# Start-up and teardown of the phases: range semaphore clears, input streaming issued inside the first routing block, zero padding cleared on GpSimd

A Trainium2 kernel in raw Bass, reviewed for correctness before it was run.

## The reference

~~~python
import numpy as np
import jax
import jax.numpy as jnp
def _softmax(x, axis=-1):
    return jax.nn.softmax(x, axis=axis)
def _gelu(x):
    return jax.nn.gelu(x, approximate=True)
def _silu(x):
    return jax.nn.silu(x)
def _sigmoid(x):
    return jax.nn.sigmoid(x)
def _layernorm(x, axis=-1, eps=1e-05):
    m = jnp.mean(x, axis=axis, keepdims=True)
    v = jnp.var(x, axis=axis, keepdims=True)
    return (x - m) / jnp.sqrt(v + eps)
def _scatter_add(tgt, idx, src, axis=0):
    return tgt.at[idx].add(src)
def _segment_sum(src, seg, n):
    return jax.ops.segment_sum(src, seg, n)
kernel_name = 'mk_macaron_d2_jaxref_r8_58c84e'
def setup_inputs(seed: int=0):
    np.random.seed(seed)
    _w = jnp.asarray
    def _L0_attn_setup():
        import jax, jax.numpy as jnp
        import numpy as np
        ALPHA = 0.99
        EMBED_DIM = 128
        SEQ_LEN = 256
        BATCH = 4
        key = jax.random.key(seed)
        k1, k2, k3 = jax.random.split(key, 3)
        x = jax.random.normal(k1, (BATCH, SEQ_LEN, EMBED_DIM), dtype=jnp.float32)
        scale = 1.0 / np.sqrt(EMBED_DIM)
        W_qkv = jax.random.uniform(k2, (3 * EMBED_DIM, EMBED_DIM), dtype=jnp.float32, minval=-scale, maxval=scale)
        b_qkv = jax.random.uniform(k3, (3 * EMBED_DIM,), dtype=jnp.float32, minval=-scale, maxval=scale)
        return {'x': x, 'W_qkv': W_qkv, 'b_qkv': b_qkv}
    _L0_attn_in = _L0_attn_setup()
    def _L0_ffn_setup():
        import jax, jax.numpy as jnp
        import numpy as np
        D_MODEL = 128
        D_FF = 512
        N_EXPERTS = 8
        TOP_K = 2
        LN_EPS = 1e-06
        def _moe(x, router_w, w1, b1, w2, b2, gamma, beta):
            B, S, D = x.shape
            x_flat = x.reshape(-1, D)
            N = x_flat.shape[0]
            logits = x_flat @ router_w
            gate_vals, gate_idx = jax.lax.top_k(logits, TOP_K)
            gate_w = jax.nn.softmax(gate_vals, axis=-1)
            gates = jnp.zeros_like(logits).at[jnp.arange(N)[:, None], gate_idx].set(gate_w)
            h = jax.nn.gelu(jnp.einsum('nd,edf->enf', x_flat, w1) + b1[:, None, :], approximate=False)
            out = jnp.einsum('enf,efd->end', h, w2) + b2[:, None, :]
            res = x_flat[None, :, :] + out
            mu = jnp.mean(res, axis=-1, keepdims=True)
            var = jnp.mean(jnp.square(res - mu), axis=-1, keepdims=True)
            normed = (res - mu) * jax.lax.rsqrt(var + LN_EPS)
            expert_out = normed * gamma[:, None, :] + beta[:, None, :]
            y = jnp.einsum('end,ne->nd', expert_out, gates)
            return y.reshape(B, S, D)
        key = jax.random.key(seed)
        ks = jax.random.split(key, 8)
        x = jax.random.normal(ks[0], (2, 256, D_MODEL), dtype=jnp.float32)
        router_w = jax.random.normal(ks[1], (D_MODEL, N_EXPERTS), dtype=jnp.float32) * 0.02
        w1 = jax.random.normal(ks[2], (N_EXPERTS, D_MODEL, D_FF), dtype=jnp.float32) * 0.02
        b1 = jnp.zeros((N_EXPERTS, D_FF), dtype=jnp.float32)
        w2 = jax.random.normal(ks[3], (N_EXPERTS, D_FF, D_MODEL), dtype=jnp.float32) * 0.02
        b2 = jnp.zeros((N_EXPERTS, D_MODEL), dtype=jnp.float32)
        gamma = jnp.ones((N_EXPERTS, D_MODEL), dtype=jnp.float32)
        beta = jnp.zeros((N_EXPERTS, D_MODEL), dtype=jnp.float32)
        return {'x': x, 'router_w': router_w, 'w1': w1, 'b1': b1, 'w2': w2, 'b2': b2, 'gamma': gamma, 'beta': beta}
    _L0_ffn_in = _L0_ffn_setup()
    def _L1_attn_setup():
        import jax, jax.numpy as jnp
        import numpy as np
        import math
        D_MODEL = 128
        N_HEADS = 16
        D_KV = 64
        INNER = N_HEADS * D_KV
        NUM_BUCKETS = 32
        MAX_DISTANCE = 128
        def _relative_position_bucket(relative_position, bidirectional=True, num_buckets=NUM_BUCKETS, max_distance=MAX_DISTANCE):
            relative_buckets = jnp.zeros_like(relative_position)
            if bidirectional:
                num_buckets //= 2
                relative_buckets = relative_buckets + (relative_position > 0).astype(jnp.int32) * num_buckets
                relative_position = jnp.abs(relative_position)
            else:
                relative_position = -jnp.minimum(relative_position, jnp.zeros_like(relative_position))
            max_exact = num_buckets // 2
            is_small = relative_position < max_exact
            rp_large = max_exact + (jnp.log(relative_position.astype(jnp.float32) / max_exact) / math.log(max_distance / max_exact) * (num_buckets - max_exact)).astype(jnp.int32)
            rp_large = jnp.minimum(rp_large, num_buckets - 1)
            return relative_buckets + jnp.where(is_small, relative_position, rp_large)
        def compute_bias(rel_bias_table, q_len, k_len):
            context = jnp.arange(q_len, dtype=jnp.int32)[:, None]
            memory = jnp.arange(k_len, dtype=jnp.int32)[None, :]
            buckets = _relative_position_bucket(memory - context, bidirectional=True)
            values = rel_bias_table[buckets]
            return jnp.transpose(values, (2, 0, 1))[None]
        key = jax.random.key(seed)
        ks = jax.random.split(key, 6)
        B, S = (2, 256)
        scale = 0.02
        return {'hidden_states': jax.random.normal(ks[0], (B, S, D_MODEL), jnp.float32), 'w_q': jax.random.normal(ks[1], (D_MODEL, INNER), jnp.float32) * scale, 'w_k': jax.random.normal(ks[2], (D_MODEL, INNER), jnp.float32) * scale, 'w_v': jax.random.normal(ks[3], (D_MODEL, INNER), jnp.float32) * scale, 'w_o': jax.random.normal(ks[4], (INNER, D_MODEL), jnp.float32) * scale, 'rel_bias_table': jax.random.normal(ks[5], (NUM_BUCKETS, N_HEADS), jnp.float32) * scale}
    _L1_attn_in = _L1_attn_setup()
    def _L1_ffn_setup():
        import jax, jax.numpy as jnp
        import numpy as np
        BLOCK = 16
        _GRID = jnp.array([0.0, 0.5, 1.0, 1.5, 2.0, 3.0, 4.0, 6.0], dtype=jnp.float32)
        _MID = jnp.array([0.25, 0.75, 1.25, 1.75, 2.5, 3.5, 5.0], dtype=jnp.float32)
        def fp4_quant_dequant(x):
            shape = x.shape
            xb = x.reshape(shape[:-1] + (shape[-1] // BLOCK, BLOCK))
            scale = jnp.max(jnp.abs(xb), axis=-1, keepdims=True) / 6.0
            scale = jnp.maximum(scale, jnp.float32(1e-12))
            xn = xb / scale
            idx = jnp.searchsorted(_MID, jnp.abs(xn))
            q = _GRID[idx] * jnp.sign(xn) * scale
            return q.reshape(shape)
        def fp4_linear(x, w):
            xq = fp4_quant_dequant(x)
            wq = fp4_quant_dequant(w)
            return jnp.einsum('bsk,nk->bsn', xq, wq)
        key = jax.random.key(seed)
        k1, k2, k3, k4 = jax.random.split(key, 4)
        H, I = (128, 352)
        x = jax.random.normal(k1, (4, 512, H), dtype=jnp.float32)
        w_gate = jax.random.normal(k2, (I, H), dtype=jnp.float32) * 0.02
        w_up = jax.random.normal(k3, (I, H), dtype=jnp.float32) * 0.02
        w_down = jax.random.normal(k4, (H, I), dtype=jnp.float32) * 0.02
        return {'x': x, 'w_gate': w_gate, 'w_up': w_up, 'w_down': w_down}
    _L1_ffn_in = _L1_ffn_setup()
    _d = {'L0_attn_x': _L0_attn_in['x'], 'L0_attn_W_qkv': _L0_attn_in['W_qkv'], 'L0_attn_b_qkv': _L0_attn_in['b_qkv'], 'L0_ffn_router_w': _L0_ffn_in['router_w'], 'L0_ffn_w1': _L0_ffn_in['w1'], 'L0_ffn_b1': _L0_ffn_in['b1'], 'L0_ffn_w2': _L0_ffn_in['w2'], 'L0_ffn_b2': _L0_ffn_in['b2'], 'L0_ffn_gamma': _L0_ffn_in['gamma'], 'L0_ffn_beta': _L0_ffn_in['beta'], 'L1_attn_w_q': _L1_attn_in['w_q'], 'L1_attn_w_k': _L1_attn_in['w_k'], 'L1_attn_w_v': _L1_attn_in['w_v'], 'L1_attn_w_o': _L1_attn_in['w_o'], 'L1_attn_rel_bias_table': _L1_attn_in['rel_bias_table'], 'L1_ffn_w_gate': _L1_ffn_in['w_gate'], 'L1_ffn_w_up': _L1_ffn_in['w_up'], 'L1_ffn_w_down': _L1_ffn_in['w_down']}
    _x0 = _d['L0_attn_x']
    _d['L0_attn_x'] = jax.random.normal(jax.random.fold_in(jax.random.key(seed), 1), (32, 256, 128), dtype=_x0.dtype)
    del _x0
    return _d
def reference(L0_attn_x, L0_attn_W_qkv, L0_attn_b_qkv, L0_ffn_router_w, L0_ffn_w1, L0_ffn_b1, L0_ffn_w2, L0_ffn_b2, L0_ffn_gamma, L0_ffn_beta, L1_attn_w_q, L1_attn_w_k, L1_attn_w_v, L1_attn_w_o, L1_attn_rel_bias_table, L1_ffn_w_gate, L1_ffn_w_up, L1_ffn_w_down):
    def _L0_attn_ref(x, W_qkv, b_qkv):
        import jax, jax.numpy as jnp
        import numpy as np
        ALPHA = 0.99
        EMBED_DIM = 128
        SEQ_LEN = 256
        BATCH = 4
        bs, sl, d = x.shape
        qkv = x @ W_qkv.T + b_qkv
        q, k, v = jnp.split(qkv, 3, axis=-1)
        idx = jnp.arange(sl)
        diff = (idx[:, None] - idx[None, :]).astype(jnp.float32)
        M = jnp.where(idx[:, None] >= idx[None, :], ALPHA ** diff, 0.0)
        dim_sqrt = jnp.float32(np.sqrt(d))
        scores = jnp.einsum('bqd,bkd->bqk', q, k) / dim_sqrt * M
        out = scores @ v
        return out
    def _L0_ffn_ref(x, router_w, w1, b1, w2, b2, gamma, beta):
        import jax, jax.numpy as jnp
        import numpy as np
        D_MODEL = 128
        D_FF = 512
        N_EXPERTS = 8
        TOP_K = 2
        LN_EPS = 1e-06
        def _moe(x, router_w, w1, b1, w2, b2, gamma, beta):
            B, S, D = x.shape
            x_flat = x.reshape(-1, D)
            N = x_flat.shape[0]
            logits = x_flat @ router_w
            gate_vals, gate_idx = jax.lax.top_k(logits, TOP_K)
            gate_w = jax.nn.softmax(gate_vals, axis=-1)
            gates = jnp.zeros_like(logits).at[jnp.arange(N)[:, None], gate_idx].set(gate_w)
            h = jax.nn.gelu(jnp.einsum('nd,edf->enf', x_flat, w1) + b1[:, None, :], approximate=False)
            out = jnp.einsum('enf,efd->end', h, w2) + b2[:, None, :]
            res = x_flat[None, :, :] + out
            mu = jnp.mean(res, axis=-1, keepdims=True)
            var = jnp.mean(jnp.square(res - mu), axis=-1, keepdims=True)
            normed = (res - mu) * jax.lax.rsqrt(var + LN_EPS)
            expert_out = normed * gamma[:, None, :] + beta[:, None, :]
            y = jnp.einsum('end,ne->nd', expert_out, gates)
            return y.reshape(B, S, D)
        return _moe(x, router_w, w1, b1, w2, b2, gamma, beta)
    def _L1_attn_ref(hidden_states, w_q, w_k, w_v, w_o, rel_bias_table):
        import jax, jax.numpy as jnp
        import numpy as np
        import math
        D_MODEL = 128
        N_HEADS = 16
        D_KV = 64
        INNER = N_HEADS * D_KV
        NUM_BUCKETS = 32
        MAX_DISTANCE = 128
        def _relative_position_bucket(relative_position, bidirectional=True, num_buckets=NUM_BUCKETS, max_distance=MAX_DISTANCE):
            relative_buckets = jnp.zeros_like(relative_position)
            if bidirectional:
                num_buckets //= 2
                relative_buckets = relative_buckets + (relative_position > 0).astype(jnp.int32) * num_buckets
                relative_position = jnp.abs(relative_position)
            else:
                relative_position = -jnp.minimum(relative_position, jnp.zeros_like(relative_position))
            max_exact = num_buckets // 2
            is_small = relative_position < max_exact
            rp_large = max_exact + (jnp.log(relative_position.astype(jnp.float32) / max_exact) / math.log(max_distance / max_exact) * (num_buckets - max_exact)).astype(jnp.int32)
            rp_large = jnp.minimum(rp_large, num_buckets - 1)
            return relative_buckets + jnp.where(is_small, relative_position, rp_large)
        def compute_bias(rel_bias_table, q_len, k_len):
            context = jnp.arange(q_len, dtype=jnp.int32)[:, None]
            memory = jnp.arange(k_len, dtype=jnp.int32)[None, :]
            buckets = _relative_position_bucket(memory - context, bidirectional=True)
            values = rel_bias_table[buckets]
            return jnp.transpose(values, (2, 0, 1))[None]
        B, S, _ = hidden_states.shape
        def shape(x):
            return jnp.transpose(x.reshape(B, S, N_HEADS, D_KV), (0, 2, 1, 3))
        q = shape(hidden_states @ w_q)
        k = shape(hidden_states @ w_k)
        v = shape(hidden_states @ w_v)
        scores = jnp.einsum('bhqd,bhkd->bhqk', q, k)
        position_bias = compute_bias(rel_bias_table, S, S)
        scores = scores + position_bias
        attn = jax.nn.softmax(scores.astype(jnp.float32), axis=-1).astype(scores.dtype)
        ctx = jnp.einsum('bhqk,bhkd->bhqd', attn, v)
        ctx = jnp.transpose(ctx, (0, 2, 1, 3)).reshape(B, S, INNER)
        return ctx @ w_o
    def _L1_ffn_ref(x, w_gate, w_up, w_down):
        import jax, jax.numpy as jnp
        import numpy as np
        BLOCK = 16
        _GRID = jnp.array([0.0, 0.5, 1.0, 1.5, 2.0, 3.0, 4.0, 6.0], dtype=jnp.float32)
        _MID = jnp.array([0.25, 0.75, 1.25, 1.75, 2.5, 3.5, 5.0], dtype=jnp.float32)
        def fp4_quant_dequant(x):
            shape = x.shape
            xb = x.reshape(shape[:-1] + (shape[-1] // BLOCK, BLOCK))
            scale = jnp.max(jnp.abs(xb), axis=-1, keepdims=True) / 6.0
            scale = jnp.maximum(scale, jnp.float32(1e-12))
            xn = xb / scale
            idx = jnp.searchsorted(_MID, jnp.abs(xn))
            q = _GRID[idx] * jnp.sign(xn) * scale
            return q.reshape(shape)
        def fp4_linear(x, w):
            xq = fp4_quant_dequant(x)
            wq = fp4_quant_dequant(w)
            return jnp.einsum('bsk,nk->bsn', xq, wq)
        gate = fp4_linear(x, w_gate)
        y = fp4_linear(x, w_up)
        h = jax.nn.silu(gate) * y
        return fp4_linear(h, w_down)
    x = L0_attn_x
    x = x + 0.5 * _L0_ffn_ref(_layernorm(x, axis=-1), L0_ffn_router_w, L0_ffn_w1, L0_ffn_b1, L0_ffn_w2, L0_ffn_b2, L0_ffn_gamma, L0_ffn_beta)
    x = x + _L0_attn_ref(_layernorm(x, axis=-1), L0_attn_W_qkv, L0_attn_b_qkv)
    x = x + 0.5 * _L0_ffn_ref(_layernorm(x, axis=-1), L0_ffn_router_w, L0_ffn_w1, L0_ffn_b1, L0_ffn_w2, L0_ffn_b2, L0_ffn_gamma, L0_ffn_beta)
    x = x + 0.5 * _L1_ffn_ref(_layernorm(x, axis=-1), L1_ffn_w_gate, L1_ffn_w_up, L1_ffn_w_down)
    x = x + _L1_attn_ref(_layernorm(x, axis=-1), L1_attn_w_q, L1_attn_w_k, L1_attn_w_v, L1_attn_w_o, L1_attn_rel_bias_table)
    x = x + 0.5 * _L1_ffn_ref(_layernorm(x, axis=-1), L1_ffn_w_gate, L1_ffn_w_up, L1_ffn_w_down)
    return x
_drawn_inputs = setup_inputs
def setup_inputs(seed=0):
    import zlib
    import numpy as np
    out = dict(_drawn_inputs(seed))
    spreads = {'L0_ffn_b1': (0.0, 0.8),
     'L0_ffn_b2': (0.0, 0.1),
     'L0_ffn_gamma': (1.0, 0.2),
     'L0_ffn_beta': (0.0, 0.1)}
    factors = {'L0_ffn_w1': 2.891,
     'L1_attn_w_q': 8.0,
     'L1_attn_w_k': 8.0,
     'L1_attn_w_v': 8.0,
     'L1_attn_w_o': 8.0,
     'L1_attn_rel_bias_table': 8.0,
     'L1_ffn_w_gate': 8.0,
     'L1_ffn_w_up': 8.0,
     'L1_ffn_w_down': 8.0}
    for name, (base, spread) in spreads.items():
        noise = np.random.default_rng([zlib.crc32(name.encode()), seed]).standard_normal(out[name].shape)
        drawn = base * np.exp(spread * noise) if base else spread * noise
        out[name] = jnp.asarray(drawn.astype(out[name].dtype))
    for name, factor in factors.items():
        out[name] = (out[name] * factor).astype(out[name].dtype)
    return out
~~~

## The kernel before

This version passed the check below.

Parts that the change does not touch are left out, as marked.

~~~python
from contextlib import ExitStack
import numpy as np
import concourse.bass as bass
import concourse.mybir as mybir
F32 = mybir.dt.float32
F16 = mybir.dt.float16
I32 = mybir.dt.int32
U32 = mybir.dt.uint32
ALU = mybir.AluOpType
ACT = mybir.ActivationFunctionType
AX = mybir.AxisListType
P = 128
D = 128
SEQ = 256
BATCH = 32
TOKENS = BATCH * SEQ
TILES = TOKENS // P
GT = 4
GROUPS = TILES // GT
GN = GT * P
SEQ_TILES = SEQ // P
GROUP_SEQS = GN // SEQ
ALPHA = 0.99
RSQRT_MAGIC = float(0x5F3759DF)
NEWTON_STEPS = 3
class Memory:
    def __init__(self, nc, stack, prefix, clears=True):
        self.nc, self.stack, self.prefix = nc, stack, prefix
        self.sems = []
        if clears:
            stack.callback(self.clear)
    def clear(self):
        if self.sems:
            with self.nc.Block() as block:
                @block.sync
                def _(sp):
                    for sem in self.sems:
                        sp.sem_clear(sem)
    def sb(self, name, shape, dtype=F32):
        return self.stack.enter_context(self.nc.sbuf_tensor(self.prefix + name, shape, dtype))
    def ps(self, name, shape, dtype=F32):
        return self.stack.enter_context(self.nc.psum_tensor(self.prefix + name, shape, dtype))
    def sem(self, name):
        self.sems.append(self.stack.enter_context(self.nc.semaphore(self.prefix + name)))
        return self.sems[-1]
class Chain:
    def __init__(self, eng, sem):
        self.eng, self.sem, self.n = eng, sem, 0
    def restart(self):
        self.eng.sem_clear(self.sem)
        self.n = 0
    def link(self, ins):
        self.n += 1
        ins.then_inc(self.sem, 1)
        self.eng.wait_ge(self.sem, self.n)
def rsqrt_guess(v, chain, y, var, t):
    chain.link(v.tensor_scalar(t.bitcast(I32), var.bitcast(I32), 1, None, ALU.logical_shift_right))
    chain.link(v.tensor_scalar(y.bitcast(I32), t.bitcast(I32), -1.0, RSQRT_MAGIC, ALU.mult, ALU.add))
def newton_step(v, chain, y, var, t):
    chain.link(v.scalar_tensor_tensor(t, y, 1.0, y, ALU.mult, ALU.mult))
    chain.link(v.scalar_tensor_tensor(t, t, -0.5, var, ALU.mult, ALU.mult))
    chain.link(v.scalar_tensor_tensor(y, t, 1.5, y, ALU.add, ALU.mult))
def rsqrt(v, chain, y, var, t):
    rsqrt_guess(v, chain, y, var, t)
    for _ in range(NEWTON_STEPS):
        newton_step(v, chain, y, var, t)
class LayerNorm:
    def __init__(self, mem, rows, eps):
        self.rows, self.eps = rows, eps
        self.stats = mem.sb("ln_stats", [P, rows, 6])
        self.mv = mem.sb("ln_mean_var", [P, rows, 2])
# ... lines 72 to 74 left out
    PARTS = 2 + NEWTON_STEPS
# ... lines 76 to 99 left out
def loop_groups(eng, first, last, body):
    if last > first:
        with eng.Fori(first, last) as i:
            body(i)
def there(i, n):
# ... lines 105 to 111 left out
def decay_attention(nc, name, x_res, ident, wqkv_dram, bqk_dram, bv_dram, decay_dram, combine):
    with ExitStack() as stack:
        m = Memory(nc, stack, name)
        wqkv = m.sb("wqkv", [P, 3 * D])
# ... lines 116 to 143 left out
        o_free = m.sem("o_free")
        block = stack.enter_context(nc.Block())
        @block.sync
        def _(sp):
            sp.dma_start(wqkv[:], wqkv_dram).then_inc(loaded, 16)
# ... lines 149 to 277 left out
EXPERTS = 8
D_FF = 512
CHUNKS = D_FF // P
TOP_K = 2
EXPERT_Z_SCALE = 2.0 ** 8
W1_SCALE = 2.0 ** 6
BLOCK_TILES = 2
BLOCK_ROWS = BLOCK_TILES * P
REGION = TOKENS + BLOCK_ROWS
ROW = D + 1
STEP = 8
STEPS = TILES // STEP
SET = 2
SET_TILES = SET * BLOCK_TILES
SETS = -(-(TOKENS * TOP_K // BLOCK_ROWS + EXPERTS - 1) // (2 * SET)) * 2
BLOCKS = SETS * SET
EMPTY_BLOCKS = BLOCKS - TOKENS * TOP_K // BLOCK_ROWS
EMPTY_START = EXPERTS * REGION
SPARE_TILES = (EXPERTS + EMPTY_BLOCKS) * BLOCK_TILES
SCATTERS = 16 * STEP * TOP_K
RING = 4
EXPERTS_AHEAD = 2
def sparse_buffers(nc):
    return (nc.dram_tensor("rows_by_expert", (EMPTY_START + EMPTY_BLOCKS * BLOCK_ROWS, ROW), F32, kind="Internal").ap(),
            nc.dram_tensor("results_by_token", (TOP_K * TOKENS + SPARE_TILES * P, D), F32, kind="Internal").ap())
def moe(nc, name, x_res, ident, a, dram_rows, dram_results, routes, top, stream):
    with ExitStack() as stack:
        m = Memory(nc, stack, name)
        w = {key: m.sb(key, shape, dtype) for key, shape, dtype in (
# ... lines 307 to 315 left out
        scattered, returned = ([top.sem(f"{name}{key}{b}") for b in range(2)] for key in ("scattered", "returned"))
        route_tokens(nc, name + "r_", x_res, ident, a, w, dram_rows, scattered, stream)
        run_experts(nc, name + "e_", ident, w, dram_rows, dram_results, returned)
        return Combine(x_res, routes, dram_results)
def route_tokens(nc, name, x_res, ident, a, w, dram_rows, scattered, stream):
    with ExitStack() as stack:
# ... lines 322 to 329 left out
        ones = m.sb("ones", [P, P], F16)
        zeros = m.sb("zeros", [P, SPARE_TILES, ROW])
        slots_f32 = m.sb("slots_f32", [P, TILES * TOP_K + SPARE_TILES])
        slots = m.sb("slots", [P, TILES * TOP_K + SPARE_TILES], U32)
# ... lines 334 to 337 left out
        top_at = m.sb("top_at", [P, STEP, 8], U32)
        top_id = m.sb("top_id", [P, STEP, TOP_K])
        spread = m.sb("spread", [P, TILES])
        tanh = m.sb("tanh", [P, TILES])
        hot = m.sb("hot", [P, TILES, TOP_K, EXPERTS])
        both = m.sb("both", [P, STEP, EXPERTS], F16)
        taken = m.sb("taken", [P, EXPERTS])
        free = m.sb("free", [P, STEP, EXPERTS])
        picked = m.sb("picked", [P, STEP, TOP_K, EXPERTS])
        row = m.sb("row", [P, TILES, TOP_K])
        target = [m.sb(f"target{b}", [P, STEP, TOP_K], U32) for b in range(2)]
        tail = m.sb("tail", [1, EXPERTS], I32)
        ln = LayerNorm(m, STEP, 1e-5)
        shift = m.sb("shift", [P, STEP])
        count = m.sb("count", [P, EXPERTS])
        count_int = m.sb("count_int", [P, EXPERTS], I32)
        blocks = m.sb("blocks", [P, EXPERTS])
        first_block = m.sb("first_block", [P, EXPERTS + 1])
        offset = m.sb("offset", [P, EXPERTS + 1])
        rise = m.sb("rise", [P, EXPERTS + 1])
        reached = m.sb("reached", [1, BLOCKS, EXPERTS + 1])
        of_block = m.sb("of_block", [1, 2, BLOCKS])
        slot_of = slots[:, 0:TILES * TOP_K].rearrange("p (t k) -> p t k", k=TOP_K)
        t_ps = [m.ps(f"t_ps{b}", [P, GN]) for b in range(2)]
        r_ps = m.ps("r_ps", [P, STEP, EXPERTS])
        f_ps = m.ps("f_ps", [P, STEP, EXPERTS])
        n_ps = m.ps("n_ps", [P, EXPERTS])
        loaded, link = m.sem("loaded"), m.sem("link")
        stats_ready, z_ready, z_turned, zT_ready = m.sem("stats_ready"), m.sem("z_ready"), m.sem("z_turned"), m.sem("zT_ready")
        logits_done, both_ready, counted = m.sem("logits_done"), m.sem("both_ready"), m.sem("counted")
        target_ready, tail_ready = m.sem("target_ready"), m.sem("tail_ready")
        spread_ready, tanh_ready, w1_ready, padded = m.sem("spread_ready"), m.sem("tanh_ready"), m.sem("w1_ready"), m.sem("padded")
        carried = m.sem("carried")
        before_ready, z_doubled = m.sem("before_ready"), m.sem("z_doubled")
        weights_loaded = m.sem("weights_loaded")
        block = stack.enter_context(nc.Block())
        FIRST_LOADS = 16 * 6
        def step_pairs(eng, pair, behind_first=None):
            pair(0)
            if behind_first:
                behind_first()
            loop_groups(eng, 1, STEPS // 2 - 1, pair)
            pair(STEPS // 2 - 1)
        def behind(j, s, n):
            return not isinstance(j, int) or 0 <= 2 * j + s + n < STEPS
        @block.sync
        def _(sp):
            sp.dma_start(router[:], a["router"]).then_inc(loaded, 16)
            sp.dma_start(expert_ids[:], a["expert_ids"].partition_broadcast(P)).then_inc(loaded, 16)
            sp.dma_start(region_start[:], a["region_start"].partition_broadcast(P)).then_inc(loaded, 16)
            sp.dma_start(before_f32[:], a["before"]).then_inc(loaded, 16)
            sp.dma_start(block_ids[:], a["block_ids"]).then_inc(loaded, 16)
            sp.dma_start(slots_f32[:], a["slots"]).then_inc(loaded, 16)
            sp.dma_start(w1[:], a["w1"]).then_inc(weights_loaded, 16)
            sp.dma_start(w["w2"][:], a["w2"]).then_inc(weights_loaded, 16)
            sp.dma_start(w["b1"][:], a["b1"]).then_inc(weights_loaded, 16)
            for key in ("affine", "b2"):
                sp.dma_start(w[key][:], a[key].partition_broadcast(P)).then_inc(weights_loaded, 16)
            sp.wait_ge(weights_loaded, 16 * 5)
            sp.wait_ge(tail_ready, 1)
            for e in range(EXPERTS):
                at = sp.value_load(tail[0:1, e:e + 1], min_val=0, max_val=EXPERTS * REGION - BLOCK_ROWS)
                sp.dma_start(dram_rows[bass.ds(at, BLOCK_ROWS), :].rearrange("(t p) d -> p t d", p=P),
                             zeros[:, e * BLOCK_TILES:(e + 1) * BLOCK_TILES, :]).then_inc(padded, 16)
            sp.dma_start(dram_rows[EMPTY_START:EMPTY_START + EMPTY_BLOCKS * BLOCK_ROWS, :].rearrange("(t p) d -> p t d", p=P),
                         zeros[:, EXPERTS * BLOCK_TILES:SPARE_TILES, :]).then_inc(padded, 16)
            sp.wait_ge(padded, 16 * (EXPERTS + 1))
        @block.vector
        def _(v):
            chain = Chain(v, link)
            def statistics(i, first):
                if stream and isinstance(i, int) and i % 2 == 0 and i // 2 < STREAM_PARTS:
                    stream.wait_part(v, i // 2)
                ln.statistics_part(v, chain, lambda r: x_res[:, i * STEP + r, :], 0)
                if not first:
                    v.wait_ge(z_ready, i)
                ln.statistics(v, chain, None, first_part=1)
                v.scalar_tensor_tensor(shift[:], ln.mv[:, :, 0], -1.0, ln.rstd[:], ALU.mult, ALU.mult).then_inc(stats_ready, 1)
            def choose(j, s):
                i = j * 2 + s
                tiles = bass.ds(i * STEP, STEP)
                v.wait_ge(logits_done, i + 1)
                chain.link(v.tensor_copy(logits[:], r_ps[:]))
                for r in range(STEP):
                    ins = v.max(top[:, r, :], logits[:, r, :])
                chain.link(ins)
                for r in range(STEP):
# ... lines 425 to 444 left out
            def pair(j):
                chain.restart()
                if stream and not isinstance(j, int):
                    for n in range(STREAM_PARTS):
                        stream.wait_part(v, n)
                for s in range(2):
                    if behind(j, s, 1):
                        statistics(j * 2 + s + 1, False)
                    choose(j, s)
            def keep_low_w1():
                for e in range(EXPERTS):
                    v.wait_ge(w1_ready, 2 * e + 1)
                    v.scalar_tensor_tensor(w["w1_low"][:, e, :, :], w1[:, e, :, :], W1_SCALE, w["w1_high"][:, e, :, :],
                                           ALU.mult, ALU.subtract).then_inc(w1_ready, 1)
            def tables():
                chain.link(v.tensor_tensor(count[:], taken[:], region_start[:], ALU.subtract))
                chain.link(v.tensor_scalar(count_int[:], count[:], float(BLOCK_ROWS - 1), None, ALU.add))
                chain.link(v.tensor_scalar(count_int[:], count_int[:], BLOCK_ROWS.bit_length() - 1, None, ALU.logical_shift_right))
                chain.link(v.tensor_copy(blocks[:], count_int[:]))
                for e in range(EXPERTS):
                    chain.link(v.tensor_tensor(first_block[:, e + 1:e + 2], first_block[:, e:e + 1], blocks[:, e:e + 1], ALU.add))
                v.memset(offset[:, EXPERTS:EXPERTS + 1], float(EMPTY_START - (BLOCKS - EMPTY_BLOCKS) * BLOCK_ROWS))
                chain.link(v.scalar_tensor_tensor(offset[:, 0:EXPERTS], first_block[:, 0:EXPERTS], -float(BLOCK_ROWS), region_start[:],
                                                  ALU.mult, ALU.add))
                v.tensor_copy(rise[:, 0:1], offset[:, 0:1])
                chain.link(v.tensor_tensor(rise[:, 1:EXPERTS + 1], offset[:, 1:EXPERTS + 1], offset[:, 0:EXPERTS], ALU.subtract))
                chain.link(v.tensor_tensor(reached[:], block_ids[:].unsqueeze(2).to_broadcast([1, BLOCKS, EXPERTS + 1]),
                                           first_block[0:1, :].unsqueeze(1).to_broadcast([1, BLOCKS, EXPERTS + 1]), ALU.is_ge))
                chain.link(v.tensor_reduce(of_block[:, 0, :], reached[:], AX.X, ALU.add))
                chain.link(v.tensor_scalar(w["expert_of"][:, EXPERTS_AHEAD:], of_block[:, 0, :], -1.0, float(EXPERTS - 1), ALU.add, ALU.min))
                chain.link(v.tensor_tensor(reached[:], reached[:], rise[0:1, :].unsqueeze(1).to_broadcast([1, BLOCKS, EXPERTS + 1]),
                                           ALU.mult))
                chain.link(v.tensor_reduce(of_block[:, 1, :], reached[:], AX.X, ALU.add))
                chain.link(v.scalar_tensor_tensor(w["row_of"][:], block_ids[:], float(BLOCK_ROWS), of_block[:, 1, :], ALU.mult, ALU.add))
            chain.restart()
            v.memset(ones[:], 1.0)
            v.memset(zeros[:], 0.0)
            chain.link(v.memset(first_block[:], 0.0))
            statistics(0, True)
            v.wait_ge(loaded, FIRST_LOADS)
            chain.link(v.tensor_copy(slots[:], slots_f32[:]))
            v.tensor_copy(zeros[:, :, D:ROW].bitcast(U32), slots[:, TILES * TOP_K:TILES * TOP_K + SPARE_TILES].unsqueeze(2))
            v.tensor_copy(before[:], before_f32[:]).then_inc(before_ready, 1)
            chain.link(v.tensor_copy(taken[:], region_start[:]))
            step_pairs(v, pair, keep_low_w1)
            v.tensor_copy(tail[:], taken[0:1, :]).then_inc(tail_ready, 1)
            tables()
            v.wait_ge(tanh_ready, 1)
            v.tensor_scalar(w["gate"][:, 0, :], tanh[:], -0.25, 0.25, ALU.mult, ALU.add)
            chain.link(v.tensor_scalar(w["gate"][:, 1, :], tanh[:], 0.25, 0.25, ALU.mult, ALU.add))
        @block.scalar
        def _(act):
            def normalise(j, s):
                i = j * 2 + s
                act.wait_ge(stats_ready, i + 1)
                if behind(j, s, -2):
                    act.wait_ge(scattered[s], j * SCATTERS)
                for r in range(STEP):
                    ins = act.activation(z[s][:, r:r + 1, 0, 0:D], x_res[:, bass.ds(i * STEP + r, 1), :], ACT.Identity,
                                         bias=shift[:, r:r + 1], scale=ln.rstd[:, r:r + 1])
                ins.then_inc(z_ready, 1)
            def second_copy(s):
                act.activation(z[s][:, :, 1, 0:D], z[s][:, :, 0, 0:D], ACT.Copy).then_inc(z_doubled, 1)
            def turned(i):
                for half in range(2):
                    act.wait_ge(z_turned, i * 2 + (half + 1))
                    act.activation(zT[:, half * GN:(half + 1) * GN], t_ps[half][:], ACT.Copy).then_inc(zT_ready, 1)
            def pair(j):
                for s in range(2):
                    normalise(j, s)
                    turned(j * 2 + s)
                    second_copy(s)
            act.preload_act_table_set("gelu_and_others")
            def keep_high_w1():
                act.wait_ge(weights_loaded, 16 * 5)
# ... lines 520 to 527 left out
        def _(pe):
# ... lines 529 to 537 left out
                    for r in range(half * GT, (half + 1) * GT):
                        ins = pe.matmul(r_ps[:, r, :], zT[:, r * P:(r + 1) * P], router[:], start=True, stop=True)
                ins.then_inc(logits_done, 1)
            def count_before(i):
                pe.wait_ge(both_ready, i + 1)
                for r in range(STEP):
                    for q in range(r):
                        pe.matmul(f_ps[:, r, :], ones[:], both[:, q, :], start=(q == 0), stop=False)
                    pe.matmul(f_ps[:, r, :], before[:], both[:, r, :], start=(r == 0), stop=True)
                for r in range(STEP):
                    ins = pe.matmul(n_ps[:], ones[:], both[:, r, :], start=(r == 0), stop=(r == STEP - 1))
                ins.then_inc(counted, 1)
            def pair(j):
                for s in range(2):
                    turn_and_route(j, s)
                    count_before(j * 2 + s)
            if stream:
                stream.wait_ident(pe)
            pe.wait_ge(loaded, FIRST_LOADS)
            pe.wait_ge(before_ready, 1)
            step_pairs(pe, pair)
        @block.gpsimd
        def _(pool):
            def pair(j):
                for s in range(2):
                    pool.wait_ge(target_ready, j * 2 + (s + 1))
                    pool.sem_inc(carried, 1)
                    pool.wait_ge(z_doubled, j * 2 + (s + 1))
                    pool.sem_inc(carried, 1)
                    for r in range(STEP):
                        for k in range(TOP_K):
                            pool.indirect_dma_start(dram_rows, bass.IndirectOffsetOnAxis(ap=target[s][:, r, k:k + 1], axis=0),
                                                    z[s][:, r, k, :], None).then_inc(scattered[s], 16)
            step_pairs(pool, pair)
            pool.wait_ge(scattered[0], STEPS // 2 * SCATTERS)
            pool.wait_ge(scattered[1], STEPS // 2 * SCATTERS)
def run_experts(nc, name, ident, w, dram_rows, dram_results, returned):
    with ExitStack() as stack:
        m = Memory(nc, stack, name)
        z = [m.sb(f"z{b}", [P, SET_TILES, ROW]) for b in range(RING)]
        slot = [m.sb(f"slot{b}", [P, SET_TILES], U32) for b in range(RING)]
        z_b2 = [m.sb(f"z_b2{b}", [P, SET_TILES, D]) for b in range(RING)]
        affine = [m.sb(f"affine{b}", [P, SET, 2, D]) for b in range(RING)]
        b2 = [m.sb(f"b2{b}", [P, SET, D]) for b in range(RING)]
        zT_high = [m.sb(f"zT_high{b}", [P, SET, BLOCK_ROWS], F16) for b in range(2)]
        zT_low = [m.sb(f"zT_low{b}", [P, SET, BLOCK_ROWS], F16) for b in range(2)]
        hT = m.sb("hT", [P, SET, CHUNKS, BLOCK_ROWS])
        res = [m.sb(f"res{b}", [P, SET_TILES, D]) for b in range(2)]
        scaled = [m.sb(f"scaled{b}", [P, SET_TILES, D]) for b in range(2)]
        result = [m.sb(f"result{b}", [P, SET_TILES, D]) for b in range(2)]
        ln = LayerNorm(m, 2 * SET_TILES, 1e-6)
        t_ps = [m.ps(f"t_ps{b}", [P, BLOCK_ROWS]) for b in range(SET)]
        h_ps = [m.ps(f"h_ps{b}", [P, 2, BLOCK_ROWS]) for b in range(CHUNKS // 2)]
        o_ps = [m.ps(f"o_ps{b}", [P, SET_TILES, D]) for b in range(2)]
        link, z_turned, high_ready, low_ready = m.sem("link"), m.sem("z_turned"), m.sem("high_ready"), m.sem("low_ready")
        z_loaded = [m.sem(f"z_loaded{b}") for b in range(RING)]
        b2_loaded = [m.sem(f"b2_loaded{b}") for b in range(RING)]
        affine_loaded = [m.sem(f"affine_loaded{b}") for b in range(RING)]
        h_done, h_ready, o_done, o_free = m.sem("h_done"), m.sem("h_ready"), m.sem("o_done"), m.sem("o_free")
        slot_ready, zb_ready, result_ready = m.sem("slot_ready"), m.sem("zb_ready"), m.sem("result_ready")
        carried = m.sem("carried")
        block = stack.enter_context(nc.Block())
        HALVES = CHUNKS // 2
        SET_LOADS = 16 * SET
        SET_RETURNS = 16 * SET_TILES
        GAMMA, BETA = range(2)
        def set_rings(eng, ring, unrolled=1):
# ... lines 605 to 622 left out
        def tiles(b):
            return slice(b * BLOCK_TILES, (b + 1) * BLOCK_TILES)
        @block.sync
        def _(sp):
            def load_rows(n, q):
                starts = load_values(w["row_of"][0:1, bass.ds(n * SET, SET)], mybir.EngineType.SP,
                                     EMPTY_START + EMPTY_BLOCKS * BLOCK_ROWS - BLOCK_ROWS)
                for b, at in enumerate(starts):
                    sp.dma_start(z[q][:, tiles(b), :], dram_rows[bass.ds(at, BLOCK_ROWS), :].rearrange("(t p) d -> p t d", p=P))\
                        .then_inc(z_loaded[q], 16)
            def load_b2(n, q):
                for b, e in enumerate(experts(mybir.EngineType.SP, n, 1)):
                    sp.dma_start(b2[q][:, b, :], w["b2"][:, bass.ds(e, 1), :].rearrange("p e d -> p (e d)")).then_inc(b2_loaded[q], 16)
            def load_affine(n, q):
                for b, e in enumerate(experts(mybir.EngineType.SP, n, 1)):
                    sp.dma_start(affine[q][:, b, :, :], w["affine"][:, bass.ds(e, 1), :, :].rearrange("p e a d -> p (e a) d"))\
                        .then_inc(affine_loaded[q], 16)
# ... lines 640 to 852 left out
class Combine:
    HALVES = 2
    HALF = GT // HALVES
    def __init__(self, x_res, routes, dram_results):
        self.x_res, self.gate = x_res, routes["gate"]
        self.results = dram_results[0:TOP_K * TOKENS, :].rearrange("(n p) d -> p n d", p=P)
# ... lines 859 to 911 left out
INNER = 352
INNER_CHUNKS = [(c, min(P, INNER - c)) for c in range(0, INNER, P)]
CHUNK_COUNT = len(INNER_CHUNKS)
PAD = CHUNK_COUNT * P - INNER
FP4_MAX = 6.0
EXPONENT = 0x7F800000
ROUND = 1.5 * 2.0 ** 22
JUST_UNDER_1 = 1.0 - 2.0 ** -23
STEP_SCALE = 2.0 ** 22
FP4_FLOOR = 1e-12
PAIR = 2
class Fp4:
    def __init__(self, mem, name, width):
        self.width, self.blocks = width, width // FP4_BLOCK
        self.peak = mem.sb(name + "_peak", [P, self.blocks])
# ... lines 927 to 959 left out
class Fp4Stream:
    def __init__(self, mem, name, width, peak):
        self.width, self.blocks, self.peak = width, width // FP4_BLOCK, peak
        self.raised = mem.sb(name + "_raised", [P, self.blocks])
# ... lines 964 to 998 left out
class Fp4Weights:
    HALVES = 2 * CHUNK_COUNT * P
    LOADS = 16 * (2 * CHUNK_COUNT + 1)
    def __init__(self, m, w_up_gate, w_down, ident, a):
        self.w_up_gate, self.w_down, self.ident, self.a = w_up_gate, w_down, ident, a
        self.rows = m.sb("rows", [P, self.HALVES + INNER])
# ... lines 1005 to 1008 left out
    def load(self, sp):
        sp.wait_ge(self.zeroed, 1)
        for n, w in enumerate((self.a["w_gate"], self.a["w_up"])):
            for c, (at, rows_here) in enumerate(INNER_CHUNKS):
                col = (n * CHUNK_COUNT + c) * P
                sp.dma_start(self.rows[0:rows_here, col:col + P], w[at:at + rows_here, :]).then_inc(self.loaded, 16)
# ... lines 1015 to 1023 left out
    def turn(self, pe):
        pe.wait_ge(self.quantised, 1)
        for n in range(2):
# ... lines 1027 to 1029 left out
            ins.then_inc(self.turned, 1)
        for c, (at, size) in enumerate(INNER_CHUNKS):
            ins = pe.transpose(self.t_ps[2][0:size, c * P:(c + 1) * P], self.rows[:, self.HALVES + at:self.HALVES + at + size],
                               self.ident[:])
        ins.then_inc(self.turned, 1)
    def keep(self, act):
        act.wait_ge(self.turned, 3)
        for n in range(2):
            act.activation(self.w_up_gate[:, n * INNER:(n + 1) * INNER], self.t_ps[n][:, 0:INNER], ACT.Copy).then_inc(self.kept, 1)
        for c, (_, size) in enumerate(INNER_CHUNKS):
            act.activation(self.w_down[0:size, c, :], self.t_ps[2][0:size, c * P:(c + 1) * P], ACT.Copy).then_inc(self.kept, 1)
        act.wait_ge(self.kept, 2 + CHUNK_COUNT)
def fp4_ffn(nc, name, x_res, ident, w_up_gate, w_down, ln, raw_there, out_dram):
    with ExitStack() as stack:
# ... lines 1044 to 1059 left out
        HALVES = GT // PAIR
        HALF_W = PAIR * INNER
# ... lines 1062 to 1071 left out
        stored, carried = m.sem("stored"), m.sem("carried")
        block = stack.enter_context(nc.Block())
        def groups_in_order(eng, body):
            loop_and_peel(eng, 2, 3, body)
        @block.sync
        def _(sp):
            def store(i):
# ... lines 1079 to 1275 left out
        def _(pe):
# ... lines 1277 to 1300 left out
            def h_turn(i, r):
# ... lines 1302 to 1307 left out
                if there(i, -1) or r > 0:
                    pe.wait_ge(hqT_ready, i * GT + r)
                for c, (at, _) in enumerate(INNER_CHUNKS):
                    ins = pe.transpose(t_ps[:, c * P:(c + 1) * P], hq[:, r * INNER + at:r * INNER + at + P], ident[:])
                ins.then_inc(h_turned, 1)
            def down(i, r):
                pe.wait_ge(hqT_ready, i * GT + (r + 1))
                if r == 0:
                    pe.wait_ge(o_free, i + 1)
                for c, (_, size) in enumerate(INNER_CHUNKS):
                    ins = pe.matmul(o_ps[:, r, :], hqT[r % 2][0:size, c, :], w_down[0:size, c, :],
                                    start=(c == 0), stop=(c == CHUNK_COUNT - 1))
# ... lines 1320 to 1354 left out
HEADS = 16
D_HEAD = 64
BUCKETS = 32
MAX_DISTANCE = 128
HUGE = float(np.finfo(np.float32).max)
QUAD = 4
QUADS = HEADS // QUAD
PROBS = 4
Z_SCALE = 2.0 ** 8
A_SCALE = 2.0 ** 4
QK_SCALE = 2.0 ** 5
B_SCALE = 2.0 ** 4
VALUE_SCALE = 2.0 ** 4
PROB_SCALE = 2.0 ** 15
SCORE_SCALE = QK_SCALE * QK_SCALE
QUAD_PAIRS = QUAD // 2
Q, K, V = range(3)
FIRST_BANK = ((Q, 0), (Q, 1), (V, 0), (V, 2))
SECOND_BANK = ((K, 0), (K, 1), (V, 1), (V, 3))
UNITS = GROUP_SEQS * QUAD
GROUP_UNITS = QUADS * UNITS
DISTANCES = 2 * SEQ
class PositionBias:
    def __init__(self, nc, m, bias, a):
        self.bias, self.a = bias, a
        self.vec_dram = nc.dram_tensor("bias_by_distance", (HEADS, DISTANCES), F32, kind="Internal").ap()
# ... lines 1381 to 1412 left out
def combine_and_prepare(nc, name, x_res, ident, bias, w_up_gate, w_down, norms, combine, a):
    with ExitStack() as stack:
        m = Memory(nc, stack, name)
        weights = Fp4Weights(m, w_up_gate, w_down, ident, a)
        position = PositionBias(nc, m, bias, a)
        link = m.sem("link")
        if combine:
            combine.allocate(m, GROUPS)
        block = stack.enter_context(nc.Block())
        @block.sync
        def _(sp):
            if combine:
# ... lines 1425 to 1472 left out
def bias_attention(nc, name, x_res, ident, bias, norms, a):
    with ExitStack() as stack:
# ... lines 1475 to 1514 left out
        max_begun = m.sem("max_begun")
        block = stack.enter_context(nc.Block())
        ACT_LEAD, ACT_USES = 1 + QUAD, HEADS + 1
        Z_BEHIND, Z_UNIT = (2, 0), 2 * UNITS
        OUT_SCALE = 1.0 / (PROB_SCALE * VALUE_SCALE)
        HIGH, LOW = range(2)
# ... lines 1521 to 1561 left out
        def projected(i, k, ahead):
            if k < GROUP_UNITS and (quad_of(k) + 1 < QUADS or ahead):
                return i, quad_of(k), k % UNITS
            return (i + 1, 0, 0) if k == GROUP_UNITS and ahead else None
        @block.sync
        def _(sp):
            sp.dma_start(wqk[:, Q], a["wq"]).then_inc(loaded, 16)
# ... lines 1569 to 1790 left out
        def _(pe):
# ... lines 1792 to 1882 left out
                    if slot:
                        project_slot(*slot)
                    if k == Z_UNIT and ahead:
                        turn_z(i + 1, z_use(i))
                    if k == 3 and not first:
                        turn_output(i - 1, 1)
                    if k == GROUP_UNITS - 1:
                        turn_output(i, 0)
            pe.wait_ge(loaded, 64)
            for n in range(QUADS):
                for j, h in enumerate(range(HEADS)[a_heads(n)]):
                    rows = slice(h % 2 * D_HEAD, h % 2 * D_HEAD + D_HEAD)
                    ins = pe.matmul(a_bank(n)[:, j, :], wvT[rows, h // 2, :], wo[rows, h // 2, :], start=True, stop=True)
                ins.then_inc(b_done, 1)
            turn_z(0, 0)
            pe.wait_ge(qk_split, 4)
            pe.wait_ge(b_kept, 2 * QUADS)
            for n in range(QUAD):
                project_first(0, 0, n, 1 + n)
                project_second(0, 0, n)
            for k in range(3):
                scores(0, k)
            project_slot(0, 0, 0)
            body(0, True, True)
            loop_groups(pe, 1, GROUPS - 1, lambda i: body(i, False, True))
            body(GROUPS - 1, False, False)
            last = GROUPS - 1
            outputs(last, GROUP_UNITS - 2)
            outputs(last, GROUP_UNITS - 1)
            turn_output(last, 1)
PHASES = ("M0", "A0", "M1", "C1", "F0", "A1", "F1")
STREAM_PARTS = 4
class Stream:
    def __init__(self, m, x_res, ident):
        self.x_res, self.ident = x_res, ident
        self.ident_in = m.sem("ident_in")
        self.x_in = [m.sem(f"x_in{n}") for n in range(STREAM_PARTS)]
    def begin(self, sp, x_dram, ident_dram):
        per = TILES // STREAM_PARTS
        for n, x_in in enumerate(self.x_in):
            sp.dma_start(self.x_res[:, n * per:(n + 1) * per, :], x_dram[:, n * per:(n + 1) * per, :]).then_inc(x_in, 16)
            if n == 0:
                sp.dma_start(self.ident[:], ident_dram).then_inc(self.ident_in, 16)
    def wait_part(self, eng, n):
        eng.wait_ge(self.x_in[n], 16)
    def wait_ident(self, eng):
        eng.wait_ge(self.ident_in, 16)
def build(nc, a, out):
    x_dram = a["x"].rearrange("(t p) d -> p t d", p=P)
    out_dram = out.rearrange("(t p) d -> p t d", p=P)
    with ExitStack() as stack:
        m = Memory(nc, stack, "top_", clears=False)
        x_res = m.sb("x_res", [P, TILES, D])
        ident = m.sb("ident", [P, P])
        stream = Stream(m, x_res, ident)
        with nc.Block() as block:
            @block.sync
            def _(sp):
                stream.begin(sp, x_dram, a["ident"])
        w_up_gate = m.sb("w_up_gate", [P, 2 * INNER])
        w_down = m.sb("w_down", [P, CHUNK_COUNT, P])
        bias = m.sb("bias", [P, SEQ_TILES, HEADS, SEQ])
        norms = LayerNorm(m, TILES, 1e-5)
        dram_rows, dram_results = sparse_buffers(nc)
        routes = {"gate": m.sb("gate", [P, TOP_K, TILES])}
        combine, raw_there = None, False
        for n, phase in enumerate(PHASES):
            if phase[0] == "A" and phase[1] == "0":
                decay_attention(nc, f"p{n}_", x_res, ident, a["wqkv"], a["bqk"], a["bv"], a["decay"], combine)
            if phase[0] == "M":
                left = moe(nc, f"p{n}_", x_res, ident, a, dram_rows, dram_results, routes, m, stream if n == 0 else None)
            if phase[0] == "C":
                combine_and_prepare(nc, f"p{n}_", x_res, ident, bias, w_up_gate, w_down, norms, combine, a)
                raw_there = combine is not None
            if phase[0] == "F":
                fp4_ffn(nc, f"p{n}_", x_res, ident, w_up_gate, w_down, norms, raw_there, out_dram if n == len(PHASES) - 1 else None)
                raw_there = False
            if phase == "A1":
                bias_attention(nc, f"p{n}_", x_res, ident, bias, norms, a)
                raw_there = True
            combine = left if phase[0] == "M" else None
def shape_constants():
    k = np.arange(P)[:, None]
    q = np.arange(SEQ)[None, :]
    def decayed(dist):
        return np.where(dist >= 0, ALPHA ** np.maximum(dist, 0), 0.0) / np.sqrt(D)
    decay = np.concatenate([decayed(q - k), decayed(q[:, 0:P] - k)], axis=1)
    distance = (SEQ - 1) - np.arange(DISTANCES)
    half, exact = BUCKETS // 2, BUCKETS // 4
    far = np.maximum(np.abs(distance), 1).astype(np.float32) / np.float32(exact)
    by_log = exact + (np.log(far) / np.float32(np.log(MAX_DISTANCE / exact)) * np.float32(half - exact)).astype(np.int32)
    bucket = np.where(np.abs(distance) < exact, np.abs(distance), np.minimum(by_log, half - 1)) + half * (distance > 0)
# ... lines 1975 to 2007 left out
def kernel(**inputs):
    import concourse.bacc as bacc
    from concourse.bass_utils import run_bass_kernel_spmd
    nc = bacc.Bacc("TRN2", target_bir_lowering=False, num_devices=1)
# ... lines 2012 to 2014 left out
    a = {k: nc.dram_tensor(names[k], v.shape, F32, kind="ExternalInput").ap() for k, v in arrays.items()}
    out = nc.dram_tensor("out", (TOKENS, D), F32, kind="ExternalOutput").ap()
# ... lines 2017 to 2020 left out
~~~

## The change

The change trims fixed cost around the phases. Each phase's semaphores are cleared by runs of consecutive numbers instead of one instruction each, and the separate opening block that started the input stream is removed. The first routing block now issues those loads itself, with part 0 and the identity first, then the small tables, then the remaining parts. The large memset of the padding buffer moves from VectorE to GpSimd, which is idle at that point, and a new semaphore `cleared` hands the buffer over.

~~~diff
--- before.py
+++ after.py
@@ -29,14 +29,17 @@
         self.sems = []
         if clears:
             stack.callback(self.clear)
     def clear(self):
-        if self.sems:
+        numbers = sorted(sem.num for sem in self.sems)
+        firsts = [n for n in numbers if n - 1 not in numbers]
+        lasts = [n for n in numbers if n + 1 not in numbers]
+        if numbers:
             with self.nc.Block() as block:
                 @block.sync
                 def _(sp):
-                    for sem in self.sems:
-                        sp.sem_clear(sem)
+                    for first, last in zip(firsts, lasts):
+                        sp.sem_clear(range(first, last + 1))
     def sb(self, name, shape, dtype=F32):
         return self.stack.enter_context(self.nc.sbuf_tensor(self.prefix + name, shape, dtype))
     def ps(self, name, shape, dtype=F32):
         return self.stack.enter_context(self.nc.psum_tensor(self.prefix + name, shape, dtype))
@@ -367,9 +370,9 @@
         logits_done, both_ready, counted = m.sem("logits_done"), m.sem("both_ready"), m.sem("counted")
         target_ready, tail_ready = m.sem("target_ready"), m.sem("tail_ready")
         spread_ready, tanh_ready, w1_ready, padded = m.sem("spread_ready"), m.sem("tanh_ready"), m.sem("w1_ready"), m.sem("padded")
         carried = m.sem("carried")
-        before_ready, z_doubled = m.sem("before_ready"), m.sem("z_doubled")
+        before_ready, z_doubled, cleared = m.sem("before_ready"), m.sem("z_doubled"), m.sem("cleared")
         weights_loaded = m.sem("weights_loaded")
         block = stack.enter_context(nc.Block())
         FIRST_LOADS = 16 * 6
         def step_pairs(eng, pair, behind_first=None):
@@ -381,14 +384,20 @@
         def behind(j, s, n):
             return not isinstance(j, int) or 0 <= 2 * j + s + n < STEPS
         @block.sync
         def _(sp):
+            if stream:
+                stream.load_part(sp, 0)
+                stream.load_ident(sp)
             sp.dma_start(router[:], a["router"]).then_inc(loaded, 16)
             sp.dma_start(expert_ids[:], a["expert_ids"].partition_broadcast(P)).then_inc(loaded, 16)
             sp.dma_start(region_start[:], a["region_start"].partition_broadcast(P)).then_inc(loaded, 16)
             sp.dma_start(before_f32[:], a["before"]).then_inc(loaded, 16)
             sp.dma_start(block_ids[:], a["block_ids"]).then_inc(loaded, 16)
             sp.dma_start(slots_f32[:], a["slots"]).then_inc(loaded, 16)
+            if stream:
+                for n in range(1, STREAM_PARTS):
+                    stream.load_part(sp, n)
             sp.dma_start(w1[:], a["w1"]).then_inc(weights_loaded, 16)
             sp.dma_start(w["w2"][:], a["w2"]).then_inc(weights_loaded, 16)
             sp.dma_start(w["b1"][:], a["b1"]).then_inc(weights_loaded, 16)
             for key in ("affine", "b2"):
@@ -477,13 +486,13 @@
                 chain.link(v.tensor_reduce(of_block[:, 1, :], reached[:], AX.X, ALU.add))
                 chain.link(v.scalar_tensor_tensor(w["row_of"][:], block_ids[:], float(BLOCK_ROWS), of_block[:, 1, :], ALU.mult, ALU.add))
             chain.restart()
             v.memset(ones[:], 1.0)
-            v.memset(zeros[:], 0.0)
             chain.link(v.memset(first_block[:], 0.0))
             statistics(0, True)
             v.wait_ge(loaded, FIRST_LOADS)
             chain.link(v.tensor_copy(slots[:], slots_f32[:]))
+            v.wait_ge(cleared, 1)
             v.tensor_copy(zeros[:, :, D:ROW].bitcast(U32), slots[:, TILES * TOP_K:TILES * TOP_K + SPARE_TILES].unsqueeze(2))
             v.tensor_copy(before[:], before_f32[:]).then_inc(before_ready, 1)
             chain.link(v.tensor_copy(taken[:], region_start[:]))
             step_pairs(v, pair, keep_low_w1)
@@ -567,8 +576,9 @@
                     for r in range(STEP):
                         for k in range(TOP_K):
                             pool.indirect_dma_start(dram_rows, bass.IndirectOffsetOnAxis(ap=target[s][:, r, k:k + 1], axis=0),
                                                     z[s][:, r, k, :], None).then_inc(scattered[s], 16)
+            pool.memset(zeros[:], 0.0).then_inc(cleared, 1)
             step_pairs(pool, pair)
             pool.wait_ge(scattered[0], STEPS // 2 * SCATTERS)
             pool.wait_ge(scattered[1], STEPS // 2 * SCATTERS)
 def run_experts(nc, name, ident, w, dram_rows, dram_results, returned):
@@ -1912,18 +1922,17 @@
             turn_output(last, 1)
 PHASES = ("M0", "A0", "M1", "C1", "F0", "A1", "F1")
 STREAM_PARTS = 4
 class Stream:
-    def __init__(self, m, x_res, ident):
-        self.x_res, self.ident = x_res, ident
+    def __init__(self, m, x_res, ident, x_dram, ident_dram):
+        self.x_res, self.ident, self.x_dram, self.ident_dram = x_res, ident, x_dram, ident_dram
         self.ident_in = m.sem("ident_in")
         self.x_in = [m.sem(f"x_in{n}") for n in range(STREAM_PARTS)]
-    def begin(self, sp, x_dram, ident_dram):
+    def load_part(self, eng, n):
         per = TILES // STREAM_PARTS
-        for n, x_in in enumerate(self.x_in):
-            sp.dma_start(self.x_res[:, n * per:(n + 1) * per, :], x_dram[:, n * per:(n + 1) * per, :]).then_inc(x_in, 16)
-            if n == 0:
-                sp.dma_start(self.ident[:], ident_dram).then_inc(self.ident_in, 16)
+        eng.dma_start(self.x_res[:, n * per:(n + 1) * per, :], self.x_dram[:, n * per:(n + 1) * per, :]).then_inc(self.x_in[n], 16)
+    def load_ident(self, eng):
+        eng.dma_start(self.ident[:], self.ident_dram).then_inc(self.ident_in, 16)
     def wait_part(self, eng, n):
         eng.wait_ge(self.x_in[n], 16)
     def wait_ident(self, eng):
         eng.wait_ge(self.ident_in, 16)
@@ -1933,13 +1942,9 @@
     with ExitStack() as stack:
         m = Memory(nc, stack, "top_", clears=False)
         x_res = m.sb("x_res", [P, TILES, D])
         ident = m.sb("ident", [P, P])
-        stream = Stream(m, x_res, ident)
-        with nc.Block() as block:
-            @block.sync
-            def _(sp):
-                stream.begin(sp, x_dram, a["ident"])
+        stream = Stream(m, x_res, ident, x_dram, a["ident"])
         w_up_gate = m.sb("w_up_gate", [P, 2 * INNER])
         w_down = m.sb("w_down", [P, CHUNK_COUNT, P])
         bias = m.sb("bias", [P, SEQ_TILES, HEADS, SEQ])
         norms = LayerNorm(m, TILES, 1e-5)
~~~

## The check

The check is the build for the chip, then a run in the instruction-level simulator with its race detector on. The run must end, and the outputs must be finite and agree with the reference within bounds. The ways it can end:

A. it passes
B. a data race: two accesses to the same memory (SBUF, PSUM or DRAM) that nothing orders, a PSUM bank conflict among them
C. a semaphore race: a wait that different increments can meet, or an increment or clear that is not ordered with a wait and can change what the wait sees
D. deadlock or hang: instructions wait on each other for ever, whether the build finds the cycle, the simulator stops, or the run times out
E. NaN or inf turns up in an output or on the way
F. wrong values: finite, but they differ from the reference by more than the check allows
G. a read of memory that was never written or still holds another tile's data, or an access out of bounds
H. the build refuses the kernel: no space, an operand or instruction that the hardware rules do not allow, or a check of the builder such as low-precision accumulation
I. the chip stops the program with an error

## The review, before the run

**`zeros`, the buffer that changes owner.** GpSimd now writes all of it: `pool.memset(zeros[:], 0.0).then_inc(cleared, 1)`. VectorE then overwrites column D after `v.wait_ge(cleared, 1)`, so the two writes are ordered.

SP reads the buffer for the padding DMAs only after `sp.wait_ge(tail_ready, 1)`. VectorE raises `tail_ready` after both its wait on `cleared` and its column write. The memset therefore reaches SP through VectorE, and no direct wait is needed. The memset covers all 32 × 129 columns, so no byte stays unwritten.

**`cleared`, counts.** There is one increment and one wait for 1 per call of `route_tokens`. The semaphore belongs to the local `m`, so it is zeroed before M1 can reuse its number. The memset sits before `step_pairs(pool, pair)` with no wait in front of it, so VectorE cannot be left waiting in a cycle.

**GpSimd starting early in M1.** Its first instruction used to be a wait on `target_ready`. Now it writes SBUF that A0 may have used. The end of a block has to hold every engine, including those without a body. The old `clear` already relied on this, since only SP has a body there while the other engines must not run ahead of the clears. The write is therefore behind A0. In M0 nothing used the bytes before.

**Removed VectorE memset.** `chain.link(v.memset(first_block[:], 0.0))` still follows `ones`, so the chain count stays consistent with its own waits.

**Input stream.** The same five DMAs increment the same top-level semaphores, 16 each. `per` is 16 tiles, which is two steps of 8. `statistics` waits for part `i // 2` at i = 0 and i = 2. `pair(j)` inside the loop (j = 1, 2) waits for all four parts. The peeled pair 3 runs after that, and its step 7 needs part 3, already awaited.

ScalarE reads `x_res` only after `stats_ready`. PE keeps `stream.wait_ident(pe)`. M1 passes `stream=None`, so no semaphore is incremented a second time.

**`loaded`.** The stream DMAs use `x_in` and `ident_in`, so `FIRST_LOADS = 16 * 6` still counts exactly the six table loads. `weights_loaded` still gets five increments of 16. None of the loads on SP has a wait before it, so the new order cannot block.

**Removed opening block.** It held only SP's DMA starts. `x_res` and `ident` have no earlier user, and every consumer waits on the stream semaphores, so nothing depended on its closing barrier.

**Range clears.** `firsts` holds numbers whose predecessor is absent and `lasts` those whose successor is absent. Both come from a sorted list, so `zip` pairs the ends of each run. For numbers 5, 6, 7, 10 the result is (5, 7) and (10, 10), giving `range(5, 8)` and `range(10, 11)`.

A top-level semaphore whose number falls between local ones, such as `scattered` or `returned`, splits a run and is not cleared. An empty list still opens no block. The callback still runs after the phase's block has closed, as before, so the clears have the same ordering with earlier waits.

**Space and numerics.** There is one more semaphore and no new SBUF or PSUM. No arithmetic changes, and the zeros are the same bytes. GpSimd does not touch PSUM here.

**Least trusted place.** `sp.sem_clear(range(first, last + 1))` needs the builder to take a range on SP, `sem.num` to exist, and the race detector to treat every number in the range as cleared. Other uses visible here, such as `Chain.restart`, pass a single semaphore. A refusal would show at build time, and an incomplete clear would show in a later phase. The exact inclusive-to-exclusive conversion suggests an existing interface.

Chances: A 0.88, B 0.03, C 0.03, D 0.01, E 0.005, F 0.01, G 0.01, H 0.02, I 0.005.

Forecast: A

## The result

The version passed the check. It also gave the right result on a Trainium2 chip.

## Which parts matter

Each of these was run through the same check:

- the change without its part at lines 1916 to 1941 (from `def __init__(self, m, x_res, ident):`) of the kernel before: was refused by the build ("AssertionError: assertion failed: bass.cur_block.is_none() /   line 1963, in build: left = moe(nc, f"p{n}_", x_res, ident, a, dram_rows, dram_results, routes, m, stream if n == 0 else None) /   line 320, in moe: route_tokens(nc, name + "r_", x_res, ident, a, w, dram_rows, scattered, stream)")

## Why

The full version passed the check and gave the right result on a chip. What follows is read from the code, except where a run is named.

**`zeros` changes writer.** GpSimd fills it with `pool.memset(zeros[:], 0.0).then_inc(cleared, 1)`. VectorE writes the slot column only after `v.wait_ge(cleared, 1)`. The Trainium skill's "GPSIMD Engine Reference" says a Pool write counts as complete once the data is in SBUF, so this wait covers the bytes.

SP reads the buffer for padding after `sp.wait_ge(tail_ready, 1)`. VectorE raises that semaphore later in its program than both the wait and the column write. One increment meets one wait per call, and `cleared` belongs to the local `m`, so it is cleared when the routing phase ends.

Without the VectorE wait, nothing would order the memset against the column write. If the memset landed last, column D would hold zeros in place of the spare slot numbers. Not run.

**The input loads move.** `per` is 64 / 4 = 16 tiles, which is two steps. `statistics(0, True)` waits for part 0, and that covers steps 0 and 1. Pair 0 calls `statistics` for steps 1 and 2, and step 2 waits for part 1.

The loop runs j = 1 and 2 and waits for all four parts at the top of each trip, before steps 3 to 6. The last pair handles step 7, whose part 3 has already arrived. ScalarE reads `x_res` behind `stats_ready`, and PE keeps `stream.wait_ident(pe)`.

Each part has its own semaphore, and each wait is for the full 16. The skill's "DMA: Bandwidth & Descriptors" gives that as the only value that means all data landed. The six table loads alone increment `loaded`, so `FIRST_LOADS = 16 * 6` stays exact. Counting stream loads on `loaded` could have let that wait pass before the tables were in. Not run.

**Range clears.** `firsts` and `lasts` come from the same sorted list, so `zip` pairs the two ends of each run. Numbers 5, 6, 7, 10 give `range(5, 8)` and `range(10, 11)`. Leaving out the `+ 1` would skip the last number of each run. A later phase given that number could then pass a wait early. Not run.

`stack.callback(self.clear)` is registered before any semaphore or block enters the stack. An `ExitStack` unwinds last in, first out, so the clear is emitted after the phase's block closes and before the next phase is built. That place is unchanged.

**The run with a part left out.** Lines 1916 to 1941 restored the old `Stream`, with `begin` and the opening block. The rest of the change still calls `stream.load_part(sp, 0)`, which the old class lacks. The build stopped with "assertion failed: bass.cur_block.is_none()".

A likely reading is that the missing method raised inside the routing block, and the unwinding then reached `clear`, which tried to open a block while one was still current. The printed trace names only the `moe` and `route_tokens` calls, so this is inferred. The run shows that the class and its call sites must change together. It says nothing about the order of loads.

**Not settled.** No run left out the memset move, the `cleared` wait or the range clears. Whether any of them saves time is not shown.

## On a chip

A simulator pass leaves open whether a real GpSimd completion means that all eight cores' bytes are in SBUF before VectorE overwrites column D. The skill's GpSimd page supports that it does, and the version gave the right result on a Trainium2 chip. The report of that result says nothing about how many runs were made.

## The review in hindsight

The forecast of A was right. The step that decided it was following `zeros` through all three engines: GpSimd's memset, VectorE's `v.wait_ge(cleared, 1)`, then SP behind `tail_ready`. That showed that SP needs no wait on `cleared`.

Counting stream parts against steps closed the other large risk, including the peeled last pair, whose `statistics` call for step 7 waits on no stream part.

The place it trusted least, `sp.sem_clear(range(first, last + 1))`, was a fair choice, since no visible line of the old kernel passes a range. The build accepted it and the check passed.

One argument was thinner than the rest. That GpSimd's early memset in M1 stays behind A0 was inferred from how the old `clear` must work, not from a printed line about block ends. The pass agrees with it but does not isolate it. The review also did not note that the routing block and the `Stream` methods depend on each other, which the run with a part left out shows. That does not affect a review of the complete version.

## What to carry to other kernels

When a buffer's first write moves to another engine, follow the buffer to its last reader and check that each hand-over has a semaphore or, between the engines' own instructions, the end of a block, counting a semaphore chain through a middle engine as valid only if that engine waits before it signals. When loads move into a later block, list every consumer by trip, peeled trips included, and match it to the wait that covers its slice. Give each load in flight its own semaphore and wait for the full 16, or let several loads share one and wait for their total, as the six table loads do on `loaded`. When testing a change by leaving parts out, expect a build refusal where a class and its call sites change together, and do not read it as evidence about ordering.
